# A change to a kernel

A Trainium2 kernel in raw Bass. Each change is traced through the code before it is run; then its result is given, and at the end why.

## The inputs

From the reference program:

~~~python
kernel_name = 'mk_decoder_postln_d2_seqx_r8_df1e29'
~~~

The reference program's inputs, by name, type and shape:

~~~text
x: float32 [1, 1024, 128]
ctx_1024: float32 [1, 6404, 128]
mask_BxS2_ik0: int32 [1, 6404]
L0_attn_W_qkv: float32 [384, 128]
L0_attn_W_out: float32 [128, 128]
L0_xattn_Wq: float32 [128, 128]
L0_xattn_bq: float32 [128]
L0_xattn_Wk: float32 [128, 128]
L0_xattn_bk: float32 [128]
L0_xattn_Wv: float32 [128, 128]
L0_xattn_bv: float32 [128]
L0_xattn_Wo: float32 [128, 128]
L0_xattn_bo: float32 [128]
L0_ffn_Wqkv: float32 [6, 128, 3072]
L0_ffn_q_scale: float32 [6, 64]
L0_ffn_k_scale: float32 [6, 64]
L0_ffn_Wo: float32 [6, 1024, 128]
L0_ffn_ln_g: float32 [6, 128]
L0_ffn_ln_b: float32 [6, 128]
L0_ffn_W1: float32 [6, 128, 682]
L0_ffn_b1: float32 [6, 682]
L0_ffn_W2: float32 [6, 341, 128]
L0_ffn_b2: float32 [6, 128]
L1_attn_qkv_w: float32 [384, 128]
L1_attn_q_norm_w: float32 [8]
L1_attn_q_norm_b: float32 [8]
L1_attn_k_norm_w: float32 [8]
L1_attn_k_norm_b: float32 [8]
L1_attn_proj_w: float32 [128, 128]
L1_attn_proj_b: float32 [128]
L1_xattn_Wq: float32 [128, 1024]
L1_xattn_Wk: float32 [128, 1024]
L1_xattn_Wv: float32 [128, 1024]
L1_xattn_Wo: float32 [1024, 128]
L1_xattn_bo: float32 [128]
L1_ffn_w_gate: float32 [384, 128]
L1_ffn_w_up: float32 [384, 128]
L1_ffn_w_down: float32 [128, 384]
~~~

## The kernel

This version passes the check below. Parts that the changes do not touch are left out, as marked.

~~~python
from contextlib import ExitStack
import numpy as np
import concourse.bass as bass
from concourse import mybir
F32 = mybir.dt.float32
F32R = mybir.dt.float32r
BF16 = mybir.dt.bfloat16
ALU = mybir.AluOpType
ACT = mybir.ActivationFunctionType
AX = mybir.AxisListType
P = 128
T = 1024
# ... lines 13 to 264 left out
def masked_attention_stage(nc, A, g):
    NCH = A["mask_rows"].shape[0]
# ... lines 267 to 317 left out
def small_attention_stage(nc, A, g, name, q_src, k_src=None, v_src=None, count=None, chunk=None):
# ... lines 319 to 340 left out
    opening = [("Q", 0, n, h) for n in range(G) for h in range(2)]
# ... lines 342 to 351 left out
    splits = [u for u in opening if u[0] in "QK"]
# ... lines 353 to 358 left out
    order = [u for units in turn_units for u in units]
    place = {u: n for n, u in enumerate(order)}
    NU = len(order)
# ... lines 362 to 388 left out
        def seen(self, u, before=0):
# ... lines 390 to 398 left out
    with ExitStack() as ctx:
# ... lines 400 to 438 left out
        S = {n: s.sem(n) for n in names}
# ... lines 440 to 473 left out
        def _(pe):
            pe.wait_ge(S["loaded"], N_LOADED)
            pe.wait_ge(S["set_up"], 2)
            def body(at_, ahead, steps, units):
                def unit(u):
# ... lines 479 to 482 left out
                    if kind == "Q":
# ... lines 484 to 529 left out
                def scores(i, off):
# ... lines 531 to 542 left out
                for (i, off), here in zip(steps, units):
                    if at_.has(off):
                        scores(i, off)
# ... lines 546 to 563 left out
        def _(act):
            act.wait_ge(S["loaded"], N_LOADED)
            act.sem_inc(S["acc_free"], 1)
            def body(at_, ahead, steps, units):
                def upper(u):
# ... lines 569 to 576 left out
                    which = 0 if kind == "Q" else 1
# ... lines 578 to 589 left out
                for u in ahead:
                    if u[0] in "QK":
                        upper(u)
                for (i, off), here in zip(steps, units):
# ... lines 594 to 637 left out
        def _(dve):
# ... lines 639 to 646 left out
            def body(at_, ahead, steps, units):
# ... lines 648 to 669 left out
                def unit(u):
                    kind, later, n, *arg = u
                    got = ring[:, at_.slot(u), :]
                    if kind == "Q":
                        h = arg[0]
                        dve.wait_ge(S["hi_done"], at_.splits_done(u))
                        ins = dve.scalar_tensor_tensor(out=q_m[:, n, cols(h)], in0=got, scalar=bias[:, 0, 0, n:n + 1],
                                                       in1=hi[:, at_.split(u) % 2, :], op0=ALU.add, op1=ALU.subtract)
                    elif kind == "K":
                        dve.wait_ge(S["hi_done"], at_.splits_done(u))
                        ins = dve.scalar_tensor_tensor(out=k_s[:, n, :], in0=got, scalar=bias[:, 1, 0, n:n + 1],
                                                       in1=hi[:, at_.split(u) % 2, :], op0=ALU.add, op1=ALU.subtract)
                    else:
                        dve.wait_ge(S["ring_ps"], at_.seen(u))
                    if kind == "V":
                        ins = dve.tensor_tensor(
                            v[:, 2 * n:2 * n + 2, :, 0:E],
                            got[:, 0:2 * D].rearrange("p (t h e) -> p t h e", t=2, e=E),
                            bias_v[:].rearrange("p (h e) -> p h e", e=E).unsqueeze(1).to_broadcast([P, 2, G * R, E]),
                            ALU.add)
                    elif kind == "M":
                        t, r = arg
                        ins = dve.tensor_reduce(top[:, n % 2, t, r:r + 1], got, AX.X, ALU.max)
                    elif kind == "T":
                        h = arg[0]
                        ins = dve.tensor_tensor(q_s[:, n % 2, cols(h)], q_m[:, n, cols(h)], got, ALU.add)
                    elif kind == "O":
                        h = arg[0]
                        dve.wait_ge(S["factor_done"], at_.count(G, G * later + n + 1))
                        if n or later or not isinstance(at_.a, int) or at_.a:
                            dve.wait_ge(S["o_sum"],
                                        at_.count(4 * G, 4 * G * later + 2 * (2 * (n - 1) + h) + 2 + O_BASE))
                        src = got.rearrange("p (t r c) -> p t r c", t=NT, c=W)[:, :, :, 0:E + 1]
                        new = factor[:, n % 2, 1, NT * h:NT * h + NT, :].unsqueeze(3).to_broadcast([P, NT, R, E + 1])
                        ins = dve.tensor_tensor(o_new[:, h, :, :, :], src, new, ALU.mult)
                    ins.then_inc(S["ring_free"], 1)
                for u in ahead:
                    if count and u == ("K", 0, 0):
                        masked(32)
                    unit(u)
                    if u[0] == "M" and u[2] == 1 and tuple(u[3:]) in MAXIMA[:4]:
                        lowest(MAXIMA.index(tuple(u[3:])), 0, 0)
                for (i, off), here in zip(steps, units):
                    n, k = divmod(i, 16)
                    if count and i == 12:
                        masked(at_.count(32, 64))
                    next_n = (group(n + 1)[0] + off, group(n + 1)[1])
                    stages = [2 * (k - AHEAD), 2 * (k - AHEAD) + 1] if k in (AHEAD, AHEAD + 1) and at_.has(next_n[0]) else []
                    for u in here:
                        unit(u)
                        if stages:
                            lowest(stages.pop(0), *next_n)
                    for stage in stages:
                        lowest(stage, *next_n)
            total = run(dve, body)
            dve.wait_ge(S["o_sum"], total * (4 * G) + O_BASE)
            dve.reciprocal(inv[:], o[:, :, :, E]).then_inc(S["inv_done"], 1)
            dve.wait_ge(S["inv_done"], 1)
            dve.tensor_tensor(att[:].rearrange("p t (h e) -> p t h e", e=E), o[:, :, :, 0:E],
                              inv[:].unsqueeze(3).to_broadcast([P, NTOK, G * R, E]), ALU.mult)\
               .then_inc(S["att_done"], 1)
            dve.wait_ge(S["y_ps"], 1)
            dve.scalar_tensor_tensor(out=y[:], in0=flat(2), scalar=bias_o[:, 0:1], in1=g.xT[:], op0=ALU.add,
                                     op1=ALU.add).then_inc(S["y_done"], 1)
            norm.vector(dve)
def cross_attention_stage(nc, A, g):
    N, HEADS = KEYS, LHEADS
    chunks = [(c, min(BANK, N - c)) for c in range(0, N, BANK)]
    tiles = [(c, min(P, N - c)) for c in range(0, N, P)]
    NCH, NT, PER = len(chunks), len(tiles), BANK // P
    OWN = NCH - 2
    TAIL = N - OWN * BANK
    def key_at(e, lo):
        return lo if lo < OWN * BANK else lo + e * TAIL
    order = [*range(OWN, NCH), *range(OWN)]
    triples = [range(j, min(j + 3, NT)) for j in range(0, NT, 3)]
    NJ = len(triples)
    groups = [range(PER * c, PER * c + PER) for c in range(NT // PER)]
    groups += [range(PER * len(groups), NT - 1), range(NT - 1, NT)]
    NV, V_EARLY = len(groups), len(groups) - 3
    N_SUM = NT - 2
    RING = 9
    class Part:
# ... lines 753 to 759 stand in the diff
                steps[0][pre] += [("Q", 0, 0)]
                for c, j in keys_at.items():
                    steps[j][pre] += [("K", c, 0)]
                    places = ((j, post), (j + 1, mid)) if c == order[-1] else ((j + 1, mid), (j + 1, post))
                    for n, (at_step, k) in enumerate(places):
                        steps[at_step][k] += [("M", c, 2 * n + m) for m in range(2)]
                steps[NJ - 1][post] += [("T", 0, 0)]
            if ends:
                steps[7 if sums else 4][post] += [("Y", 0, 0)]
            if fills and sums:
                where = {item: (j, k) for j, step in enumerate(steps) for k, items in enumerate(step) for item in items}
                for n, c in enumerate(order):
                    assert where["K", c, 0] < where["M", c, 0]
                    assert n + 3 >= NCH or where["M", c, NTOK // 2 - 1] < where["K", order[n + 3], 0]
            elif fills:
                steps[0][pre] += [("Q", 0, 0)]
                for n, c in enumerate(order):
                    steps[n + 1][pre] += [("K", c, 0)]
                    steps[n + 2][mid] += [("M", c, m) for m in range(NTOK // 2)]
                steps[NCH + 2][mid] += [("T", 0, 0)]
            for v in values:
                if not sums:
                    at_step = min(v + 3, NCH + 1)
                else:
                    at_step = (PER * v + PER - 1) // 3 + 2 if v < V_EARLY else (6, 10, 11)[v - V_EARLY]
                steps[at_step][pre] += [("V", v, 0)]
            self.sums, self.fills, self.ends, self.values = sums, fills, ends, values
            self.place, self.freed, self.copied = {}, [], []
            self.steps = []
            for step in steps:
                out = []
                for items in step:
                    out.append([(len(self.place) + n, *item) for n, item in enumerate(items)])
                    for item in items:
                        self.place[item] = len(self.freed)
                        self.freed.append(item[0] != "V")
                self.steps.append(out)
            self.kinds = [item[0] for item in self.place]
            self.n = len(self.kinds)
            self.n_freed = sum(self.freed)
            self.n_copied = self.n - self.n_freed
    early, late = range(V_EARLY), range(V_EARLY, NV)
    first = Part(False, True, False, range(NV))
    head_0 = Part(True, True, False, ())
    odd = Part(True, True, True, early)
    even = Part(True, True, True, late)
    head_15 = Part(True, False, True, ())
    ending = Part(False, False, True, ())
    LOOPS = (HEADS - 2) // 2
    loop_n, loop_freed = odd.n + even.n, odd.n_freed + even.n_freed
    assert loop_n % 2 == 0
    with ExitStack() as ctx:
        s = Scope(nc, ctx, "xat")
        ctxT = s.sb("ctxT", [P, N])
        w_qk = s.sb("w_qk", [P, 2, 2 * P])
        w_v = s.sb("w_v", [P, P])
        w_o = s.sb("w_o", [P, 2, D])
        bias_o = s.sb("bias_o", [P, 1])
        k_hl = s.sb("k_hl", [P, N + TAIL], F32R)
        k_h1 = s.sb("k_h1", [P, N + TAIL], F32R)
        k_up = s.sb("k_up", [P, 3, BANK], F32R)
        v = s.sb("v", [P, NT, P])
        q_hh = s.sb("q_hh", [P, 2, T], F32R)
        q_lm = s.sb("q_lm", [P, 2, T], F32R)
        p_full = s.sb("p_full", [P, RING, T])
        part = s.sb("part", [P, NTOK, NCH])
        top = s.sb("top", [P, NTOK])
        ones = s.sb("ones", [P, GROUP])
        p_sum = s.sb("p_sum", [P, 2, T])
        inv = s.sb("inv", [P, BANK])
        o_raw = s.sb("o_raw", [P, BANK])
        o = s.sb("o", [P, BANK])
        y = s.sb("y", [P, T])
        sc = s.ps("sc", [P, 3, BANK])
        acc = s.ps("acc", [P, BANK])
        ring = s.ps("ring", [P, 2, 2, BANK])
        names = ("consts", "set_up", "pool_set", "w_even", "w_odd", "wv_loaded", "wo_even", "wo_odd", "ctx_loaded", "ring_ps",
                 "ring_free", "hi_done", "up_done", "copy_done", "v_done", "top_done", "s_ps", "exp_done", "sum_done",
                 "fold_done", "pv_done", "acc_free", "inv_done", "o_done", "y_sum")
        S = {n: s.sem(n) for n in names}
# ... lines 840 to 890 left out
        def _(sp):
            sp.dma_start(w_qk[:, 0, :], A["L1_xattn_wqk"][0]).then_inc(S["w_even"], 16)
            for n, c in enumerate(order):
# ... lines 894 to 914 left out
                fetch(w_o[:, 1, :], "L1_xattn_wo2", i * 2 + 3, S["wo_odd"])
        @block.tensor
        def _(pe):
            def body(at_):
                part, e = at_.part, at_.e
                prev, nxt = 1 - e, 1 - e
                def item(l, kind, c, t):
                    slot, last_in = place_of(at_, l), before(part, l)
                    if last_in >= 0 and not part.freed[last_in]:
                        pe.wait_ge(S["v_done"], at_.filled_through(last_in))
                    elif last_in >= 0 or part is not first:
                        pe.wait_ge(S["ring_free"], at_.free_through(last_in))
                        if last_in >= 0 and part.kinds[last_in] == "K":
                            upper = sum(k in "QK" for k in part.kinds[:last_in + 1])
                            pe.wait_ge(S["hi_done"], at_.heads(NCH + 1, NCH + 1 + upper))
                    if kind == "Q":
                        pe.wait_ge(S["w_odd" if nxt else "w_even"], at(at_.i, 16, 16 * ((at_.head + 1) // 2 + 1)))
                        for h in range(2):
                            last = pe.matmul(slot[:, h, :], w_qk[:, nxt, 0:P], g.xT[:, cols(h)], start=True, stop=True)
                    elif kind == "K":
                        lo, width = chunks[c]
                        if part is first:
                            pe.wait_ge(S["ctx_loaded"], 16 * (order.index(c) + 1))
                        last = pe.matmul(slot[:, 0, 0:width], w_qk[:, nxt, P:2 * P], ctxT[:, lo:lo + width],
                                         start=True, stop=True)
                    elif kind == "V":
                        if c == 0:
                            pe.wait_ge(S["wv_loaded"], at(at_.i, 16, 16 if part is first else 32))
                        if part is first:
                            pe.wait_ge(S["ctx_loaded"], 16 * (order.index(min(c, NCH - 1)) + 1))
                        for m, tile in enumerate(groups[c]):
                            lo, size = tiles[tile]
                            last = pe.matmul(slot[0:size, 0, m * P:(m + 1) * P], ctxT[:, lo:lo + size], w_v[:],
                                             start=True, stop=True, skip_group_check=True)
                    elif kind == "M":
                        lo, width = chunks[c]
                        lo = key_at(nxt, lo)
                        n = order.index(c)
                        if t == 0:
                            pe.wait_ge(S["hi_done"], at_.heads(NCH + 1, NCH + 1 + n + 2))
                        pe.matmul(slot[:, 0, 0:width], q_hh[0:GROUP, nxt, 2 * t * P:(2 * t + 1) * P],
                                  k_hl[0:GROUP, lo:lo + width], start=True, stop=True)
                        last = pe.matmul(slot[:, 1, 0:width], q_hh[GROUP:P, nxt, (2 * t + 1) * P:(2 * t + 2) * P],
                                         k_up[GROUP:P, n % 3, 0:width], start=True, stop=True)
                    elif kind == "T":
                        pe.wait_ge(S["top_done"], at_.heads(1, 2))
                        for m in range(NTOK):
                            last = pe.matmul(slot[:, m // 4, m % 4 * P:(m % 4 + 1) * P],
                                             top[:, m:m + 1].to_broadcast([P, P]), g.ident[:],
                                             start=True, stop=True, skip_group_check=True)
                    elif kind == "U":
                        pe.wait_ge(S["fold_done"], at_.heads(1, 0))
                        for h in range(2):
                            last = pe.matmul(slot[h * GROUP:(h + 1) * GROUP, 0, :], ones[:], p_sum[:, prev, cols(h)],
                                             start=True, stop=True, skip_group_check=True)
                    elif kind == "Y":
                        pe.wait_ge(S["wo_odd" if prev else "wo_even"], at(at_.i, 16, 16 * ((at_.head - 1) // 2 + 1)))
                        pe.wait_ge(S["o_done"], at_.heads(1, 1))
                        for h in range(2):
                            half = slice(h * GROUP, (h + 1) * GROUP)
                            last = pe.matmul(slot[:, h, :], w_o[half, prev, :], o[half, :], start=True, stop=True)
                    last.then_inc(S["ring_ps"], 1)
                def weigh(t, e, before):
                    lo, size = tiles[t]
                    pe.wait_ge(S["exp_done"], at_.heads(2 * NT, 2 * (before + t + 1)))
                    for h in range(2):
                        last = pe.matmul(acc[h * GROUP:(h + 1) * GROUP, :], v[0:size, t, e * GROUP:(e + 1) * GROUP],
                                         p_full[0:size, at_.buffer(t), cols(h)], start=(t == 0),
                                         stop=(t == NT - 1), skip_group_check=True)
                    last.then_inc(S["pv_done"], 1)
                def score(n):
                    j, h = divmod(n, 2)
                    lo, size = tiles[j]
                    lo = key_at(e, lo)
                    if n >= 3 or part is not head_0:
                        pe.wait_ge(S["exp_done"], at_.heads(2 * NT, n - 2))
                    to = sc[0:size, n % 3, :]
                    pe.matmul(to, k_hl[:, lo:lo + size], q_hh[:, e, cols(h)], start=True, stop=False)
                    pe.matmul(to, k_h1[:, lo:lo + size], q_lm[:, e, cols(h)], start=False, stop=True)\
                      .then_inc(S["s_ps"], 1)
# ... lines 995 to 1001 stand in the diff
                        pe.wait_ge(S["ring_free"], at_.free(0))
                        if part is head_0:
                            pe.wait_ge(S["v_done"], NV)
                            pe.wait_ge(S["set_up"], 2)
# ... lines 1006 to 1012 stand in the diff
                    for it in mid:
                        item(*it)
                    if j == 0 and part.ends:
                        for t in triples[-1]:
                            weigh(t, prev, -NT)
                    if part.sums and j >= 1:
                        if j == 1:
                            if at_.head:
                                pe.wait_ge(S["acc_free"], at_.heads(1, 0))
                            pe.wait_ge(S["v_done"], at(at_.i, NV, NV if at_.head <= 1 else NV + V_EARLY)
                                       if part is not head_15 else (LOOPS + 1) * NV)
                        if part is even and groups[V_EARLY][0] in triples[j - 1]:
                            pe.wait_ge(S["v_done"], at(at_.i, NV, 2 * NV))
                        for t in triples[j - 1]:
                            weigh(t, e, 0)
                    for it in post:
                        item(*it)
            run(pe, body)
            norm.tensor(pe, c=HEADS + 1)
        @block.scalar
        def _(act):
            def body(at_):
                part, e = at_.part, at_.e
                nxt = 1 - e
                hi = 0
                def fill(l, kind, c, t):
                    nonlocal hi
                    slot = place_of(at_, l)
                    act.wait_ge(S["ring_ps"], at_.shown(l + 1))
                    if kind == "Q":
                        hi += 1
                        act.activation(q_hh[:, nxt, :].rearrange("p (a b) -> p a b", a=2), slot[:, :, :],
                                       ACT.Copy).then_inc(S["hi_done"], 1)
                    elif kind == "K":
                        hi += 1
                        lo, width = chunks[c]
                        lo = key_at(nxt, lo)
                        act.activation(k_up[GROUP:P, order.index(c) % 3, 0:width], slot[GROUP:P, 0, 0:width],
                                       ACT.Copy).then_inc(S["up_done"], 1)
                        act.activation(k_hl[0:GROUP, lo:lo + width], slot[0:GROUP, 0, 0:width], ACT.Copy)\
                           .then_inc(S["hi_done"], 1)
                        copies.append((lo, width, hi))
                    elif kind == "V":
                        if part is odd:
                            act.wait_ge(S["pv_done"], at_.heads(NT, groups[c][-1] + 1))
                        elif part is even:
                            act.wait_ge(S["pv_done"], at_.heads(NT, 0))
                        size, k = tiles[groups[c][0]][1], len(groups[c])
                        act.activation(v[0:size, groups[c][0]:groups[c][0] + k, :],
                                       slot[0:size, 0, 0:k * P].rearrange("p (t e) -> p t e", e=P), ACT.Copy)\
                           .then_inc(S["v_done"], 1)
                def buffer_free(t):
                    if t >= RING:
                        act.wait_ge(S["pv_done"], at_.heads(NT, t - RING + 1))
                        act.wait_ge(S["sum_done"], at_.heads(N_SUM, max(1, t - RING)))
                    elif part is not head_0:
                        held = NT - 1 - (NT - 1 - t) % RING
                        act.wait_ge(S["pv_done"], at_.heads(NT, held - NT + 1))
                        if held == NT - 1:
                            act.wait_ge(S["fold_done"], at_.heads(1, 0))
                        else:
                            act.wait_ge(S["sum_done"], at_.heads(N_SUM, held - N_SUM))
                def weights(n):
                    t, h = divmod(n, 2)
                    size = tiles[t][1]
                    if h == 0:
                        buffer_free(t)
                    act.wait_ge(S["s_ps"], at_.heads(2 * NT, n + 1))
                    act.activation(p_full[0:size, at_.buffer(t), cols(h)], sc[0:size, n % 3, :], ACT.Exp,
                                   scale=GROUP ** -0.5).then_inc(S["exp_done"], 1)
                for j, (pre, _, _) in enumerate(part.steps):
# ... lines 1084 to 1095 stand in the diff
                    if part.ends and j == 0:
                        act.wait_ge(S["pv_done"], at_.heads(NT, 0))
                        act.wait_ge(S["o_done"], at_.heads(1, 0))
                        act.activation(o_raw[:], acc[:], ACT.Copy).then_inc(S["acc_free"], 1)
                    for lo, width, n in copies:
                        act.wait_ge(S["hi_done"], at_.heads(NCH + 1, NCH + 1 + n))
                        act.activation(k_h1[0:GROUP, lo:lo + width], k_hl[0:GROUP, lo:lo + width], ACT.Copy)\
                           .then_inc(S["copy_done"], 1)
            run(act, body)
            norm.scalar(act)
        @block.gpsimd
        def _(pool):
            cells = ((k_h1[GROUP:P, :], 0.0), (k_h1[GROUP:GROUP + 1, :], 1.0), (q_lm[GROUP:P, :, :], 0.0))
            for n, (ap, value) in enumerate(cells):
                if n:
                    pool.wait_ge(S["pool_set"], n)
                pool.memset(ap.bitcast(F32), value).then_inc(S["pool_set"], 1)
            pool.wait_ge(S["pool_set"], len(cells))
            pool.sem_inc(S["set_up"], 1)
            def body(at_):
                if not at_.part.sums:
                    return
                e = at_.e
                for t in range(1, NT - 1):
                    pool.wait_ge(S["exp_done"], at_.heads(2 * NT, 2 * (t + 1)))
                    if t == 1:
                        pool.wait_ge(S["o_done"], at_.heads(1, 1 if at_.head == 0 else 0))
                        first_in = p_full[:, at_.buffer(0), :]
                    else:
                        pool.wait_ge(S["sum_done"], at_.heads(N_SUM, t - 1))
                        first_in = p_sum[:, e, :]
                    pool.tensor_tensor(p_sum[:, e, :], first_in, p_full[:, at_.buffer(t), :], ALU.add)\
                        .then_inc(S["sum_done"], 1)
                last = tiles[NT - 1][1]
                pool.wait_ge(S["exp_done"], at_.heads(2 * NT, 2 * NT))
                pool.wait_ge(S["sum_done"], at_.heads(N_SUM, N_SUM))
                pool.tensor_tensor(p_sum[0:last, e, :], p_sum[0:last, e, :], p_full[0:last, at_.buffer(NT - 1), :],
                                   ALU.add).then_inc(S["fold_done"], 1)
            run(pool, body)
        @block.vector
        def _(dve):
            dve.memset(ones[:], 1.0).then_inc(S["set_up"], 1)
            dve.sem_inc(S["o_done"], 1)
            dve.wait_ge(S["consts"], 16)
            dve.tensor_scalar(y[:], g.xT[:], bias_o[:, 0:1], None, ALU.add).then_inc(S["y_sum"], 1)
            def body(at_):
                part_, e = at_.part, at_.e
                prev, nxt = 1 - e, 1 - e
                hi = 0
                for step in part_.steps:
                    for l, kind, c, t in [it for items in step for it in items]:
                        if kind == "V":
                            continue
                        slot = place_of(at_, l)
                        if kind == "Q":
                            dve.wait_ge(S["hi_done"], at_.heads(NCH + 1, NCH + 2))
                        elif kind == "K":
                            hi += 1
                            dve.wait_ge(S["up_done"], at_.heads(NCH, NCH + hi))
                        else:
                            dve.wait_ge(S["ring_ps"], at_.shown(l + 1))
                        if kind == "Q":
                            pair = lambda ap: ap.rearrange("p (a b) -> p a b", a=2)
                            ins = dve.tensor_tensor(pair(q_lm[0:GROUP, nxt, :]), slot[0:GROUP, :, :],
                                                    pair(q_hh[0:GROUP, nxt, :]), ALU.subtract)
                        elif kind == "K":
                            lo, width = chunks[c]
                            key = slice(key_at(nxt, lo), key_at(nxt, lo) + width)
                            ins = dve.tensor_tensor(k_hl[GROUP:P, key], slot[GROUP:P, 0, 0:width],
                                                    k_up[GROUP:P, order.index(c) % 3, 0:width], ALU.subtract)
                        elif kind == "M":
                            ins = dve.tensor_reduce(part[:, 2 * t:2 * t + 2, c], slot[:, :, 0:chunks[c][1]], AX.X,
                                                    ALU.max)
                        elif kind == "T":
                            if part_ is first:
                                dve.wait_ge(S["set_up"], 2)
                            ins = dve.tensor_scalar(q_lm[GROUP:GROUP + 1, nxt, :].rearrange("p (a b) -> p a b", a=2),
                                                    slot[GROUP:GROUP + 1, :, :], -1.0, None, ALU.mult)
                        elif kind == "U":
                            ins = dve.reciprocal(inv[:], slot[:, 0, :])
# ... lines 1176 to 1188 left out
                        if kind == "M" and (c, t) == (order[-1], NTOK // 2 - 1):
# ... lines 1190 to 1269 left out
def local_stage(nc, A, g):
    L = A["L0_ffn_w"].shape[0]
    with ExitStack() as ctx:
# ... lines 1273 to 1319 left out
        S = {n: s.sem(n) for n in names}
# ... lines 1321 to 1418 left out
        def _(pe):
            pe.wait_ge(S["setup"], 4)
            def steps(i):
# ... lines 1422 to 1459 left out
                def scores(x):
# ... lines 1461 to 1564 left out
                def step(kind, n):
# ... lines 1566 to 1581 left out
                    elif kind == "S":
                        scores(n)
# ... lines 1584 to 1942 left out
        S = {n: s.sem(n) for n in names}
# ... lines 1944 to 2179 left out
~~~

## The check

Each version is built for the chip and then run in the instruction-level simulator with its race detector on. The run must end, and the outputs must be finite and agree with the reference within bounds. A version can fail by a data race, a semaphore race, a deadlock, NaN or inf, wrong values, a read of memory that it has not written, or a refusal by the build. The simulator fills memory that was never written with NaN and refuses most reads of bytes that still belong to an earlier tile.

## Change 1, to the kernel above

~~~diff
--- before.py
+++ after.py
@@ -753,7 +753,7 @@
         def __init__(self, sums, fills, ends, values):
             steps = [[[], [], []] for _ in range(NJ if sums else NCH + 3)]
             pre, mid, post = range(3)
-            keys_at = dict(zip(order, (0, 1, 2, 3, 4, 5, 7, 8, 9, 11, 12, 13, 15)))
+            keys_at = dict(zip(order, (0, 1, 2, 3, 4, 6, 7, 8, 10, 11, 12, 14, 15)))
             if ends:
                 steps[3 if sums else 1][post] += [("U", 0, 0)]
             if fills and sums:
@@ -995,7 +995,7 @@
                 for j, (pre, mid, post) in enumerate(part.steps):
                     scores = [2 * t + h for t in triples[j] for h in range(2)] if part.sums else []
                     for it in pre:
-                        if it[1] == "Q" or not scores:
+                        if it[1] in "QK" or not scores:
                             item(*it)
                     if part.sums and j == 0:
                         pe.wait_ge(S["copy_done"], at_.heads(NCH, NCH))
@@ -1006,7 +1006,7 @@
                     for n in scores[:3]:
                         score(n)
                     for it in pre:
-                        if it[1] != "Q" and scores:
+                        if it[1] not in "QK" and scores:
                             item(*it)
                     for n in scores[3:]:
                         score(n)
@@ -1084,12 +1084,12 @@
                     copies = []
                     scores = [2 * t + h for t in triples[j] for h in range(2)] if part.sums else []
                     for it in pre:
-                        if it[1] == "Q" and scores:
+                        if it[1] in "QK" and scores:
                             fill(*it)
                     for n in scores[:3]:
                         weights(n)
                     for it in pre:
-                        if it[1] != "Q" or not scores:
+                        if it[1] not in "QK" or not scores:
                             fill(*it)
                     for n in scores[3:]:
                         weights(n)
~~~

### Trace

1. The hunks.
- `keys_at`: K steps for `order` go from (0,1,2,3,4,5,7,8,9,11,12,13,15) to (0,1,2,3,4,6,7,8,10,11,12,14,15). This moves K and M items in `ring`, and writes of `k_up`, `k_hl` and `k_h1`.
- PE, first pre loop: K is issued ahead of the step-0 waits and `scores[:3]`.
- PE, second loop: only V remains after three scores.
- ACT, first loop: K is filled before `weights(n)` for the first three.
- ACT, second loop: V only, or all items when there are no scores.

2. Sizes. The tuple has 13 entries, so NCH = 13, OWN = 11 and order = 11, 12, 0..10. NV = 14 and V_EARLY = 11. V 10 lands at (43)//3+2 = 16, and M of the last chunk uses step 16, so NJ = 17 fits both; NT is 50 or 51. Item counts do not change, so `loop_n % 2` keeps its value.

3. Builder asserts. K at (j, pre) precedes M at (j+1, mid), or (15, post) for the last. The second assert needs j_n + 1 < j_(n+3): 1<3, 2<4, 3<6, 4<7, 5<8, 7<10, 8<11, 9<12, 11<14, 12<15. All hold.

4. Does K overwrite keys still to be scored? For c < 11, `key_at` returns the same columns for both heads. Chunk c holds tiles 4c..4c+3, last scored in step (4c+3)//3: 1,2,3,5,6,7,9,10,11,13,14 for c = 0..10. New K steps are 2,3,4,6,7,8,10,11,12,14,15, always one later. The old step 5 for c = 3 shared a step with tile 15, which would have broken with K first; the new table moves it to 6, and likewise 9→10 and 13→14. ACT writes after `act.wait_ge(S["ring_ps"], at_.shown(l + 1))`; the Trainium skill's TensorE page says matmuls complete in program order, so those scores are over. DVE writes the lower half after `up_done`. The `k_h1` copies come later still on ACT. Closed.

5. Step 0: K(11) now precedes the `copy_done` and `ring_free` free(0) waits. Its matmul reads `w_qk`, already waited for by Q, and `ctxT`. Its slot is guarded by its own `free_through(last_in)`; for l = 1 that index lies in the previous part, and the helper's body is left out. Q already used that path at l = 0. The output goes to the nxt tail columns, whose scores belonged to the previous head. `k_up` slot 0 was last read by PE M with n = 12, earlier in PE order, and by DVE's K(10), which precedes the final M and T frees in DVE order. Scores of this head still stand behind both waits. This closes as far as the printed lines show.

6. `k_up` reuse: K n+3 is issued after M n on PE by step 3, and ACT waits for K's `ring_ps`. DVE's read of slot n precedes its frees of M n; K n+3 waits on a later or equal slot occupant. For K4 (order index 6, step 7) in `odd`, the occupant two back is M of chunk 2, long after DVE read index 3. For `even`, V11 sits between K3 and K4, so the occupant is K3. Closed.

7. A ring slot reused straight after K: steps 6, 10 and 14 have no M. In `even`, step 7 K4 reuses K3's slot; PE waits for `ring_free` and also `hi_done` through `part.kinds[last_in] == "K"`. In `odd`, V3 at step 7 has K3 as occupant and takes the same branch. V13 at step 11 has V12 as occupant and waits for `v_done`, incremented by ACT in step 10. All of these counts come from `place`, so they follow the new positions.

8. Step 15: pre K10 (odd also V9), mid M9 0,1, post M9 2,3 then M10 0,1; step 16 mid M10 2,3, post T. M10's first item waits for `hi_done` for 14 fills, given by ACT before its weights of step 15. DVE's final-maximum test still matches the last M item.

9. Can the earlier K deadlock? PE at K in step j waits for DVE to free an item from step j-1 or earlier, or for a K fill of an earlier step. ACT then waits for that K, which PE issues before any score of step j. `scores[3:]` of step j-1 need only exps of step j-1. `buffer_free(3j+2)` needs pv of tile 3j-7, weighed by step j-1. Step 0 needs tiles 45..47 of the old head, weighed at step 16; the slot held by NT-1 is reached at t = 4 or 5 in step 1, after PE's `weigh` of `triples[-1]` in step 0 mid. Step 1's K waits only for Q's free, given by DVE after `hi_done`. No cycle.

10. Issue order against item numbers: in pre, K is appended before V, so K-then-V order equals l order on PE, ACT and DVE, and `shown(l + 1)` stays monotone. In `first` there are no scores, so the old order stands on both engines. V fills in `odd` wait for tile 4v+3, weighed one step earlier.

11. The weight-fetch conditions are partly left out; K10 stays at step 15, though its item number falls by four. Nothing printed ties a fetch to a fixed number.

12. Weighing: the riskiest access is K3's write of shared `k_hl` columns ahead of step scores, closed by its move to step 6 and the `ring_ps` wait. The table and the reordering agree; the forecast is a pass, with residual risk in the unseen helpers and fetch waits.

Verdict before the run: it passes the check (chance of passing: 88 in 100).

### Result

The version passed the check.

## Why change 1 passed

A near version failed with a data race:

~~~text
RaceCondition: Single-core race (core 0)
WRITE(xat_k_hl) without proper synchronization with prior op READ(xat_k_hl) which is PE instruction #8650, but this WRITE is only synchronized with PE instructions through #8647.
Prior Instruction I-13907 :  PE Matmult wait:S[xat_exp_done]>=29 out=[dt.float32@xat_sc_set+512:[[1536, 128], [1, 512]]] in=[dt.float32r@xat_q_hh_set+512:[[2048, 128], [1, 512]], dt.float32r@xat_k_hl_set+1920:[[7176, 128], [1, 128]]] start_tensor_calc=True stop_tensor_calc=False tile_size=(128, 128) tile_position=(0, 0) 
[cut]
~~~

From that version to this one:

~~~diff
--- before.py
+++ after.py
@@ -754,5 +754,5 @@
             steps = [[[], [], []] for _ in range(NJ if sums else NCH + 3)]
             pre, mid, post = range(3)
-            keys_at = dict(zip(order, (0, 1, 2, 3, 4, 5, 7, 8, 9, 11, 12, 13, 15)))
+            keys_at = dict(zip(order, (0, 1, 2, 3, 4, 6, 7, 8, 10, 11, 12, 14, 15)))
             if ends:
                 steps[3 if sums else 1][post] += [("U", 0, 0)]
~~~

The riskiest point is the shared part of `k_hl`. For c below 11, `key_at` gives both heads the same columns, and K is now issued ahead of a step's scores. A chunk may be refilled only after the step that scores its last tile.

With `order` = 11, 12, 0..10, chunk 3 holds tiles 12 to 15, and tile 15 is scored in step 5. The near version kept K(3) at step 5. Its message names the read: `xat_k_hl_set+1920` is tile 15, and `xat_exp_done` >= 29 is n = 31. The write had synchronized only through PE #8647, while that read is #8650. This fits a fill waiting for the K matmul issued just before n = 30 and 31 (likely, as the message is cut before the writer).

The table `(0, 1, 2, 3, 4, 6, 7, 8, 10, 11, 12, 14, 15)` moves chunks 3, 6 and 9 from 5, 9 and 13 to 6, 10 and 14. Every shared chunk then follows its last score by one step. The fill's `act.wait_ge(S["ring_ps"], at_.shown(l + 1))` covers those earlier scores, because matmuls complete in program order, as the Trainium skill's TensorE page states. DVE follows through `up_done`. The deciding rule comes from the code and that page; the message confirms the hazard.

On a chip. No chip run of this version is shown, and a pass in the simulator leaves that open.

The trace in hindsight. The forecast was right. Step 4 decided it: last scores at steps 1,2,3,5,6,7,9,10,11,13,14 against K at 2,3,4,6,7,8,10,11,12,14,15, and it named tile 15 as what would break at step 5. The row pitch 7176 in the message gives TAIL = 772 and N = 6404, hence NT = 51, so the open choice in step 2 is settled and the slot in step 9 is reached at t = 5. Steps 5, 7 and 11 rested in part on left-out helpers or fetch lines; the pass settles them for the checker only.

To carry over. When a fill is moved ahead of a step's reads of the same single-buffered columns, compute for each chunk the step of its last read. Check that the fill's step is strictly later.
